# A change to a kernel

A Trainium2 kernel in raw Bass. Each change is traced through the code before it is run; then its result is given, and at the end why.

## The reference

~~~python
import numpy as np
import jax
import jax.numpy as jnp
def _softmax(x, axis=-1):
    return jax.nn.softmax(x, axis=axis)
def _gelu(x):
    return jax.nn.gelu(x, approximate=True)
def _silu(x):
    return jax.nn.silu(x)
def _sigmoid(x):
    return jax.nn.sigmoid(x)
def _layernorm(x, axis=-1, eps=1e-05):
    m = jnp.mean(x, axis=axis, keepdims=True)
    v = jnp.var(x, axis=axis, keepdims=True)
    return (x - m) / jnp.sqrt(v + eps)
def _scatter_add(tgt, idx, src, axis=0):
    return tgt.at[idx].add(src)
def _segment_sum(src, seg, n):
    return jax.ops.segment_sum(src, seg, n)
kernel_name = 'mk_gnn_preln_d2_gnn_r8_002305'
def setup_inputs(seed: int=0):
    np.random.seed(seed)
    _w = jnp.asarray
    def _rec_inputs():
        import jax
        import jax.numpy as jnp
        _gk = jax.random.key(seed)
        x = -0.0005121 + 1.001 * jax.random.normal(jax.random.fold_in(_gk, 1), (12500, 32), jnp.float32)
        src = jax.random.randint(jax.random.fold_in(_gk, 2), (200000,), 0, 12500, jnp.int32)
        dst = jax.random.randint(jax.random.fold_in(_gk, 3), (200000,), 0, 12500, jnp.int32)
        _o = jnp.argsort(dst, stable=True)
        src = src[_o]
        dst = dst[_o]
        edge_attr_32 = 0.000216709 + 1.00012 * jax.random.normal(jax.random.fold_in(_gk, 12), (200000, 32), jnp.float32)
        edge_attr_4 = 0.000714719 + 1.00021 * jax.random.normal(jax.random.fold_in(_gk, 13), (200000, 4), jnp.float32)
        return (x, src, dst, edge_attr_32, edge_attr_4)
    x, src, dst, edge_attr_32, edge_attr_4 = _rec_inputs()
    def _L0_gnn_setup():
        import jax, jax.numpy as jnp
        import numpy as np
        MUL = 8
        N_NODES = 12500
        N_EDGES = 100000
        EDGE_DIM = 32
        MLP_DIM = 64
        W_NUMEL = 4 * MUL * MUL
        ALPHA = 0.25
        C110 = 1.0 / np.sqrt(3.0)
        SI_SCALE = 1.0 / np.sqrt(MUL)
        key = jax.random.key(seed)
        ks = jax.random.split(key, 10)
        node_attr = jax.random.normal(ks[0], (N_NODES, 4 * MUL), dtype=jnp.float32)
        edge_index = jax.random.randint(ks[1], (2, N_EDGES), 0, N_NODES, dtype=jnp.int64)
        edge_sh = jax.random.normal(ks[2], (N_EDGES, 4), dtype=jnp.float32)
        edge_feat = jax.random.normal(ks[3], (N_EDGES, EDGE_DIM), dtype=jnp.float32)
        W1 = jax.random.normal(ks[4], (EDGE_DIM, MLP_DIM), dtype=jnp.float32) / np.sqrt(EDGE_DIM)
        b1 = jnp.zeros((MLP_DIM,), dtype=jnp.float32)
        W2 = jax.random.normal(ks[5], (MLP_DIM, W_NUMEL), dtype=jnp.float32) / np.sqrt(MLP_DIM)
        b2 = jnp.zeros((W_NUMEL,), dtype=jnp.float32)
        si_w0 = jax.random.normal(ks[6], (MUL, MUL), dtype=jnp.float32)
        si_w1 = jax.random.normal(ks[7], (MUL, MUL), dtype=jnp.float32)
        return {'node_attr': node_attr, 'edge_index': edge_index, 'edge_sh': edge_sh, 'edge_feat': edge_feat, 'W1': W1, 'b1': b1, 'W2': W2, 'b2': b2, 'si_w0': si_w0, 'si_w1': si_w1}
    _L0_gnn_all = _L0_gnn_setup()
    _L0_gnn_in = {k: v for k, v in _L0_gnn_all.items() if k in ('W1', 'b1', 'W2', 'b2', 'si_w0', 'si_w1')}
    del _L0_gnn_all
    def _L1_gnn_setup():
        import jax, jax.numpy as jnp
        import numpy as np
        N_NODES = 12500
        N_EDGES = 200000
        D_FEAT = 32
        key = jax.random.key(seed)
        k_feat, k_src, k_dst = jax.random.split(key, 3)
        feat = jax.random.normal(k_feat, (N_NODES, D_FEAT), dtype=jnp.float32)
        eps = jnp.zeros((1,), dtype=jnp.float32)
        edge_src = jax.random.randint(k_src, (N_EDGES,), 0, N_NODES, dtype=jnp.int32)
        edge_dst = jax.random.randint(k_dst, (N_EDGES,), 0, N_NODES, dtype=jnp.int32)
        return {'feat': feat, 'eps': eps, 'edge_src': edge_src, 'edge_dst': edge_dst}
    _L1_gnn_all = _L1_gnn_setup()
    _L1_gnn_in = {k: v for k, v in _L1_gnn_all.items() if k in ('eps',)}
    del _L1_gnn_all
    return {'x': x, 'src': src, 'dst': dst, 'edge_attr_32': edge_attr_32, 'edge_attr_4': edge_attr_4, 'L0_gnn_W1': _L0_gnn_in['W1'], 'L0_gnn_b1': _L0_gnn_in['b1'], 'L0_gnn_W2': _L0_gnn_in['W2'], 'L0_gnn_b2': _L0_gnn_in['b2'], 'L0_gnn_si_w0': _L0_gnn_in['si_w0'], 'L0_gnn_si_w1': _L0_gnn_in['si_w1'], 'L1_gnn_eps': _L1_gnn_in['eps']}
def reference(x, src, dst, edge_attr_32, edge_attr_4, L0_gnn_W1, L0_gnn_b1, L0_gnn_W2, L0_gnn_b2, L0_gnn_si_w0, L0_gnn_si_w1, L1_gnn_eps):
    import jax
    import jax.numpy as jnp
    def _L0_gnn_ref(node_attr, edge_index, edge_sh, edge_feat, W1, b1, W2, b2, si_w0, si_w1):
        import jax, jax.numpy as jnp
        import numpy as np
        MUL = 8
        N_NODES = 12500
        N_EDGES = 100000
        EDGE_DIM = 32
        MLP_DIM = 64
        W_NUMEL = 4 * MUL * MUL
        ALPHA = 0.25
        C110 = 1.0 / np.sqrt(3.0)
        SI_SCALE = 1.0 / np.sqrt(MUL)
        n = node_attr.shape[0]
        e = edge_sh.shape[0]
        h = jax.nn.relu(edge_feat @ W1 + b1)
        w = (h @ W2 + b2).reshape(e, 4, MUL, MUL)
        w_000, w_011, w_101, w_110 = (w[:, 0], w[:, 1], w[:, 2], w[:, 3])
        s = node_attr[:, :MUL]
        v = node_attr[:, MUL:].reshape(n, MUL, 3)
        src, dst = (edge_index[0], edge_index[1])
        s_e = s[src]
        v_e = v[src]
        sh0 = edge_sh[:, 0]
        sh1 = edge_sh[:, 1:4]
        m0 = ALPHA * (jnp.einsum('ei,eio->eo', s_e * sh0[:, None], w_000) + C110 * jnp.einsum('eim,em,eio->eo', v_e, sh1, w_110))
        m1 = ALPHA * (jnp.einsum('ei,em,eio->eom', s_e, sh1, w_011) + jnp.einsum('eim,eio->eom', v_e * sh0[:, None, None], w_101))
        out0 = jax.ops.segment_sum(m0, dst, num_segments=n)
        out1 = jax.ops.segment_sum(m1.reshape(e, MUL * 3), dst, num_segments=n).reshape(n, MUL, 3)
        out0 = out0 + SI_SCALE * (s @ si_w0)
        out1 = out1 + SI_SCALE * jnp.einsum('nim,io->nom', v, si_w1)
        return jnp.concatenate([out0, out1.reshape(n, MUL * 3)], axis=-1)
    def _L1_gnn_ref(feat, eps, edge_src, edge_dst):
        import jax, jax.numpy as jnp
        import numpy as np
        N_NODES = 12500
        N_EDGES = 200000
        D_FEAT = 32
        neigh = jax.ops.segment_sum(feat[edge_src], edge_dst, num_segments=feat.shape[0])
        return (1.0 + eps) * feat + neigh
    edge_index = jnp.stack([src, dst])
    h = jnp.maximum(_layernorm(x, axis=-1), 0.0)
    x = x + _L0_gnn_ref(h, edge_index, edge_attr_4, edge_attr_32, L0_gnn_W1, L0_gnn_b1, L0_gnn_W2, L0_gnn_b2, L0_gnn_si_w0, L0_gnn_si_w1)
    h = jnp.maximum(_layernorm(x, axis=-1), 0.0)
    x = x + _L1_gnn_ref(h, L1_gnn_eps, src, dst)
    return x
_drawn_inputs = setup_inputs
def setup_inputs(seed=0):
    import zlib
    import numpy as np
    out = dict(_drawn_inputs(seed))
    spreads = {'L0_gnn_b1': (0.0, 0.1), 'L0_gnn_b2': (0.0, 0.1)}
    factors = {}
    for name, (base, spread) in spreads.items():
        noise = np.random.default_rng([zlib.crc32(name.encode()), seed]).standard_normal(out[name].shape)
        drawn = base * np.exp(spread * noise) if base else spread * noise
        out[name] = jnp.asarray(drawn.astype(out[name].dtype))
    for name, factor in factors.items():
        out[name] = (out[name] * factor).astype(out[name].dtype)
    return out
~~~

## The kernel

This version passes the check below. Parts that the changes do not touch are left out, as marked.

~~~python
from contextlib import ExitStack
import numpy as np
import concourse.bass as bass
from concourse import mybir
from concourse.alu_op_type import AluOpType as ALU
F32 = mybir.dt.float32
I32 = mybir.dt.int32
BF16 = mybir.dt.bfloat16
F16 = mybir.dt.float16
ACT = mybir.ActivationFunctionType
AX = mybir.AxisListType
P = 128
N_NODES, D = 12500, 32
N_EDGES, D_EDGE, D_MLP, MUL = 200000, 32, 64, 8
SLOTS = -(-N_NODES // P)
NODES = SLOTS * P
TILES = 8
GROUP = TILES * P
QUAD = TILES // 2 * P
SUBS = P // D_EDGE
SUB = GROUP // SUBS
GROUPS = 2 * -(-N_EDGES // (2 * GROUP))
# ... lines 23 to 25 left out
PAIRS = GROUPS // 2
WIN = P
# ... lines 28 to 32 left out
TO_INTEGER = 1.5 * 2.0 ** 23
CHUNK = 16
# ... lines 35 to 41 stand in the diff
OUT_CHUNKS = -(-SLOTS // OUT_CHUNK)
SHARED = SLOTS // OUT_CHUNK
SPLIT = PARTS * D
SPAN = 12
BANK = 512
# ... lines 47 to 52 stand in the diff
FAR_COL, ANY_COL, BASE_COL, LO_COL = 2, 6, 7, 8
ROW = LO_COL + CTILES + CTILES % 2
PRE = 4
FIRST_PRE = 2
ONLINE = CTILES - PRE
SPOTS = (2, 2, 2, 2, 2, 2)
ROUNDS = 3 * PRE
# ... lines 60 to 66 left out
def online_before(i):
    if isinstance(i, int) and i < FIRST_PRE:
        return CTILES * i
    return ONLINE * i + FIRST_PRE * PRE
def windows_at(i):
    return len(online_tiles(i)) - 3
# ... lines 73 to 75 left out
def build(nc, x, src, src_gathered, dst_gathered, src_counted, dst_counted, dst_groups, dst_tiles, edge_t, sh, w1, b1, w2, b2, si0, si1, eps, out):
    table_1 = nc.dram_tensor("table_1", (NODES, D), F32).ap()
    table_2 = nc.dram_tensor("table_2", (NODES, SPLIT), BF16).ap()
    pre_table = nc.dram_tensor("pre_table", (PAIRS, P, PRE * COUNTED), BF16).ap()
    group_table = nc.dram_tensor("group_table", (PAIRS * ROW,), I32).ap()
    ctx = ExitStack()
    with ctx:
        def sb(name, shape, dt=F32):
            return ctx.enter_context(nc.sbuf_tensor(name, shape, dt))
        def ps(name, shape):
            return ctx.enter_context(nc.psum_tensor(name, shape, F32))
        def sem(name):
# ... lines 88 to 104 stand in the diff
            taken_split[0] = a + n
            return h_split[:, :, :].rearrange("p s d -> p (s d)").bitcast(F32)[:, a:a + n]
        dst_g = h_split[0:PAIRS, :, :].rearrange("p s d -> p (s d)").bitcast(I32)[:, 0:2 * GROUP]\
# ... lines 108 to 114 left out
        iota_i = sb("iota_i", [P, P], I32)
        neg_iota = sb("neg_iota", [P, P])
        identity = sb("identity", [P, P])
# ... lines 118 to 127 left out
        table = sb("table", [P, PAIRS, ROW], I32)
        flags = [sb(f"flags{k}", [1, PAIRS, 2]) for k in range(2)]
        fallback_flags = sb("fallback_flags", [1, PAIRS])
        fallback_upto = sb("fallback_upto", [1, PAIRS])
        fallback_rows = sb("fallback_rows", [1, PAIRS], I32)
        ones_row = sb("ones_row", [1, GROUPS])
# ... lines 134 to 146 stand in the diff
        is_key = [space_keys[:, b * COUNTED // 2:(b + 1) * COUNTED // 2].bitcast(BF16)
                  for b in range(KEYED)]
        taken = [0]
        def in_keys(*shape):
            a, n = taken[0], int(np.prod(shape))
            taken[0] = a + n
# ... lines 153 to 159 stand in the diff
        tile_mask = sb("tile_mask", [SPREAD, CTILES])
        tile_node = sb("tile_node", [SPREAD, CTILES])
        node_in_tile = sb("node_in_tile", [SPREAD, 1])
# ... lines 163 to 175 left out
        onehot_2 = [oh[:, :, :].rearrange("p t n -> p (t n)")[:, 0:GATHERED * WIN // 2].bitcast(BF16)
# ... lines 177 to 207 left out
        counts_ps = [b[:, :].rearrange("p (b n) -> p b n", n=BANK) for b in banks]
        nm_ps = [counts_ps[c // 3 % 2][:, c % 3, :] for c in range(len(STEPS) - 1)]
        win_bank = ps("win_bank", [P, BANK])
        win_ps = win_bank[:, 0:WIN]
        self_ps = [win_bank, ps("last_bank", [P, BANK])]
        counted_win_ps = win_bank[rows_of[1], WIN:2 * WIN]
# ... lines 214 to 221 stand in the diff
        s_group_out = sem("s_group_out")
        s_group_in = sem("s_group_in")
        s_si = sem("s_si")
        s_iota = sem("s_iota")
        s_iota_f = sem("s_iota_f")
        s_ident = sem("s_ident")
        s_zero = sem("s_zero")
# ... lines 229 to 233 left out
        s_flags = sem("s_flags")
        s_eps = sem("s_eps")
        s_base = sem("s_base")
        s_tables = sem("s_tables")
# ... lines 238 to 247 left out
        s_x3 = sem("s_x3")
# ... lines 249 to 259 left out
        s_onehot = [sem(f"s_onehot{k}") for k in range(2)]
# ... lines 261 to 272 left out
        s_acc = [sem(f"s_acc{k}") for k in range(2)]
        s_pre_keyed = sem("s_pre_keyed")
# ... lines 275 to 281 stand in the diff
        s_far_dst = [sem(f"s_far_dst{k}") for k in range(2)]
        s_far_onehot = [sem(f"s_far_onehot{k}") for k in range(2)]
# ... lines 284 to 286 left out
        s_iota_key = sem("s_iota_key")
        s_source_in = sem("s_source_in")
        s_source = sem("s_source")
        s_keys = sem("s_keys")
# ... lines 291 to 297 left out
        s_split = sem("s_split")
        s_keyed = sem("s_keyed")
# ... lines 300 to 307 stand in the diff
        s_counted_win = sem("s_counted_win")
# ... lines 309 to 311 left out
        def _(sp):
# ... lines 313 to 346 left out
            sp.dma_start(table[:, :, :].rearrange("p a b -> p (a b)"),
# ... lines 348 to 354 stand in the diff
                    loads(2 * i + j, i, j, False)
                if i - 1 >= FIRST_PRE:
# ... lines 357 to 364 left out
            for u in range(2):
# ... lines 366 to 372 stand in the diff
                             h_split[:, a:b, :]).then_inc(s_table[1], 16)
# ... lines 374 to 392 stand in the diff
                if c < SHARED:
# ... lines 394 to 397 left out
        def _(pool):
            pool.iota(iota_i[:, :], pattern=[[1, P]], base=0, channel_multiplier=0).then_inc(s_iota, 1)
# ... lines 400 to 486 left out
        def _(act):
# ... lines 488 to 534 left out
            def one_hot(g, j):
                if not (isinstance(g, int) and g == 0):
                    act.wait_ge(s_onehot[0], g)
                tiles = message_tiles(g)
# ... lines 539 to 555 left out
            def staging(i, u, spot):
                first = sum(SPOTS[0:spot])
                for r in range(first, first + SPOTS[spot]):
                    act.wait_ge(s_pre_mm, ROUNDS * (i - FIRST_PRE) + r + 1)
# ... lines 560 to 567 stand in the diff
                if j == 0 and (not isinstance(i, int) or i - 1 >= FIRST_PRE):
# ... lines 569 to 603 left out
            def middle(c):
                a, b = steps[c]
                act.wait_ge(s_rest, c + 1)
                act.activation(part[1][:, a:b, :], scratch[:, a:b, :], ACT.Copy).then_inc(s_middle, 1)
            n_steps = len(steps)
            for c in range(n_steps + 2):
# ... lines 610 to 613 left out
                if c < n_steps:
# ... lines 615 to 641 stand in the diff
            counts_out(0, 0)
            act.wait_ge(s_x3, n_steps)
            act.wait_ge(s_split, n_steps)
            for i in range(1, 4):
                counts_out(i, i % 2)
            with act.Fori(2, PAIRS // 2) as n:
# ... lines 648 to 655 stand in the diff
                    act.wait_ge(s_parts_add, PARTS * (c - 1))
                act.activation(parts_sb[c % 2].rearrange("p s r d -> p (s r d)"),
                               counts_ps[c % 2][:, 2, 0:BANK_SLOTS * SPLIT], ACT.Copy).then_inc(s_parts, 1)
        @block.tensor
        def _(pe):
# ... lines 661 to 663 left out
            def far_sums(k, i, j, rows, group, flag):
                with pe.If(flag):
# ... lines 666 to 672 left out
                    with pe.Fori(0, SLOTS) as w:
                        pe.wait_ge(s_far_onehot[k], done + w + 1)
                        pe.wait_ge(s_far_acc[k], done + w + 1)
                        tiles = message_tiles(group) if k == 0 else CTILES if j else GATHERED
# ... lines 677 to 800 left out
            pe.wait_ge(s_msg, GROUPS)
            pe.wait_ge(s_onehot[0], GROUPS)
            far_sums(0, PAIRS - 1, 1, msg[1], GROUPS - 1, flag)
            pe.wait_ge(s_acc[0], GROUPS - 1)
            window_sums(0, msg[1], onehot[1], LAST_TILES)
            pe.wait_ge(s_acc[0], GROUPS)
            pe.wait_ge(s_pre_staged, ROUNDS * (PAIRS - FIRST_PRE))
            to_node_major()
# ... lines 809 to 835 stand in the diff
                pe.matmul(counted_win_ps, counted_sb[u][:, :], place[u][:, :], start=True, stop=True)\
                  .then_inc(s_counted_win, 1)
            def second_layer(i, n, u):
                phase = online_before(i if isinstance(i, int) else FIRST_PRE + u)
                for k in range(len(online_tiles(i))):
# ... lines 841 to 846 left out
                    for b in range(3):
                        mm = pe.matmul(counts_ps[(phase + k) % 2][:, b, 0:BANK_KEYS], is_part[b4][:, :],
                                       is_key[b4][:, b * BANK_KEYS:(b + 1) * BANK_KEYS],
                                       start=True, stop=True)
# ... lines 851 to 858 stand in the diff
                        if not isinstance(i, int) or i >= 1:
                            pe.wait_ge(s_acc[1], i)
                        if not isinstance(i, int) or i >= 3:
                            pe.wait_ge(s_counted_acc, i - 2)
                        if not isinstance(i, int) or i >= 2:
                            pe.wait_ge(s_counted_sb, i - 1)
# ... lines 865 to 870 left out
            pe.wait_ge(s_nm_add[0], len(STEPS) - 1)
# ... lines 872 to 889 stand in the diff
        @block.vector
        def _(dve):
            def mean(c, a, b):
                dve.tensor_reduce(stat[:, 0, a:b], x_nm[:, a:b, :], AX.X, ALU.add).then_inc(s_mean, 1)
            def center(c, a, b):
                dve.wait_ge(s_mean, c + 1)
                dve.scalar_tensor_tensor(
                    out=h_nm[:, a:b, :], in0=stat[:, 0, a:b].unsqueeze(2).broadcast_to([P, b - a, D]),
                    scalar=-1.0 / D, in1=x_nm[:, a:b, :], op0=ALU.mult, op1=ALU.add).then_inc(s_centered, 1)
# ... lines 899 to 969 left out
            dve.tensor_tensor(base_flag[:, ANY_COL:ANY_COL + 1],
                              base_flag[:, FAR_COL + 2:FAR_COL + 3],
                              base_flag[:, FAR_COL + 3:FAR_COL + 4], ALU.max).then_inc(s_base, 1)
# ... lines 973 to 978 left out
            dve.tensor_scalar(w2_sb[:, 2 * MUL * MUL:], w2_sb[:, 2 * MUL * MUL:], ALPHA, None, ALU.mult)\
               .then_inc(s_w2, 1)
            dve.tensor_scalar(one_plus_eps[:, :], eps_gin[:, :], 1.0, None, ALU.add).then_inc(s_eps, 1)
# ... lines 982 to 988 stand in the diff
                with dve.If(flag):
                    done = dve.value_load(far_rounds[k][0:1, bass.ds(group, 1)], min_val=0,
                                          max_val=GROUPS * SLOTS)
                    tiles = TILES if k == 0 else CTILES if j else GATHERED
                    away = far[:, 0:tiles]
                    if k == 1 and j == 1:
                        nodes = dst_c[:, bass.ds(i * CTILES, CTILES)]
                        dve.tensor_scalar(away, key[:, bass.ds(i * CTILES, CTILES)], -1.0, None,
# ... lines 997 to 1003 stand in the diff
                    dve.scalar_tensor_tensor(out=away, in0=nodes, scalar=1.0,
                                             in1=away, op0=ALU.add, op1=ALU.mult)
# ... lines 1006 to 1034 left out
            def messages(g, i, j, first):
# ... lines 1036 to 1093 left out
                add = None if isinstance(g, int) and g == 0 else \
# ... lines 1095 to 1100 left out
                if add is not None:
                    add()
                dve.wait_ge(s_p_sh, g + 1)
                dve.wait_ge(s_sum_a, g + 1)
# ... lines 1105 to 1139 stand in the diff
                dve.tensor_scalar(tile_below[:, :], tile_iota[:, :], float(SPAN), None, ALU.is_lt)
                dve.drain()
# ... lines 1142 to 1149 left out
                dve.tensor_reduce(column[:, :], of_tile_sb[:, :, :], AX.X, ALU.add)
                dve.drain()
                dve.scalar_tensor_tensor(out=column[:, :], in0=column[:, :], scalar=node_in_tile[:, :],
# ... lines 1153 to 1171 stand in the diff
                    dve.tensor_tensor(in_pairs(offset), in_pairs(dst_c[:, :]),
# ... lines 1173 to 1179 stand in the diff
                    dve.tensor_scalar(keys, keys, -1.0, None, ALU.add).then_inc(s_keys, 1)
            dve.wait_ge(s_source, 4)
            def pre_keyed(i, u, half):
                starts = [min(s for s in range(6) if sum(SPOTS[0:s + 1]) > 3 * t) for t in range(PRE)]
                if half == 0:
                    if not isinstance(i, int) or i >= FIRST_PRE + 2:
                        dve.wait_ge(s_pre_mm, ROUNDS * (i - FIRST_PRE - 1))
                    dve.tensor_tensor(
                        pre_part[u][:, :, :], iota_part[:, :].unsqueeze(1).broadcast_to([P, PRE, P]),
                        src_part[:, bass.ds(i * CTILES, PRE)].unsqueeze(2).broadcast_to([P, PRE, P]),
                        ALU.is_equal).then_inc(s_pre_keyed, 1)
                for t in range(PRE):
                    if (starts[t] >= 2) == bool(half):
                        if not isinstance(i, int) or i >= FIRST_PRE + 1:
                            dve.wait_ge(s_pre_mm, ROUNDS * (i - FIRST_PRE - 1) + 3 * (t + 1))
                        dve.tensor_scalar(pre_key[t], iota_key[:, :], key[:, bass.ds(i * CTILES + t, 1)],
# ... lines 1196 to 1203 stand in the diff
                pre_keyed(FIRST_PRE, 0, half)
            with dve.Fori(1, PAIRS // 2 - 1) as n:
# ... lines 1206 to 1246 left out
            for c in range(n_steps + 1):
# ... lines 1248 to 1256 left out
                if c == 0:
                    dve.wait_ge(s_pre_out, 16 * (PAIRS - FIRST_PRE))
# ... lines 1259 to 1261 left out
                    scaled(FIRST + c - 1, *steps[c - 1])
            dve.wait_ge(s_gathered_in, 16)
# ... lines 1264 to 1270 stand in the diff
                if isinstance(i, int) and i == 0:
# ... lines 1272 to 1282 stand in the diff
                    i, u, k = i + 1, 1 - u, k - len(tiles)
                phase = online_before(i if isinstance(i, int) else FIRST_PRE + u)
                tile, b4, column_of = online_before(i) + k, (phase + k) % KEYED, CTILES * i + online_tiles(i)[k]
                if not (isinstance(i, int) and tile < KEYED):
                    dve.wait_ge(s_counts_mm, tile - KEYED + 1)
                dve.tensor_scalar(is_part[b4][:, :], iota_part[:, :], src_part[:, bass.ds(column_of, 1)],
# ... lines 1289 to 1294 stand in the diff
                dve.tensor_scalar(place[u][:, :], iota_part[0:SPREAD, :],
                                  column[:, bass.ds(i - 2, 1)], None, ALU.is_equal).then_inc(s_place, 1)
            def add_gathered(i, base):
                dve.wait_ge(s_win[1], i + 1)
                window = acc[1][:, bass.ds(base, WIN)]
                dve.tensor_tensor(window, window, win_ps[rows_of[1], :], ALU.add).then_inc(s_acc[1], 1)
            def add_counted(i, base):
                dve.wait_ge(s_counted_win, i - 1)
                window = acc[1][:, bass.ds(base, WIN)]
                dve.tensor_tensor(window, window, counted_win_ps, ALU.add).then_inc(s_counted_acc, 1)
            def base_of(i, j):
                return dve.value_load(table[0:1, i, j:j + 1], min_val=0, max_val=NODES - 1)
            def second_layer(i, u):
                old = not isinstance(i, int) or i >= 2
                for t in range(len(online_tiles(i))):
# ... lines 1310 to 1312 left out
                    if t < len(HALVES):
# ... lines 1314 to 1319 stand in the diff
                                dve.wait_ge(s_counted_acc, i - 2)
                            if not isinstance(i, int) or i >= 1:
                                dve.wait_ge(s_acc[1], i)
                            far_windows(1, i, 0, 2 * i)
                            far_windows(1, i, 1, 2 * i + 1)
                    if t == windows_at(i) + 2:
                        if not isinstance(i, int) or i >= 3:
                            dve.wait_ge(s_counted_acc, i - 2)
# ... lines 1328 to 1330 left out
                        if old:
                            dve.wait_ge(s_acc[1], i + 1)
# ... lines 1333 to 1339 left out
            dve.wait_ge(s_keys, 6)
# ... lines 1341 to 1349 stand in the diff
                for u in range(2):
# ... lines 1351 to 1353 left out
            for i in (PAIRS, PAIRS + 1):
                dve.wait_ge(s_counted_acc, i - 2)
# ... lines 1356 to 1416 left out
~~~

## The check

Each version is built for the chip and then run in the instruction-level simulator with its race detector on. The run must end, and the outputs must be finite and agree with the reference within bounds. A version can fail by a data race, a semaphore race, a deadlock, NaN or inf, wrong values, a read of memory that it has not written, or a refusal by the build. The simulator fills memory that was never written with NaN and refuses most reads of bytes that still belong to an earlier tile.

## Change 1, to the kernel above

~~~diff
--- before.py
+++ after.py
@@ -35,7 +35,7 @@
 CHUNKS = -(-SLOTS // CHUNK)
 PARTS = 3
 STEPS = [0, 16, 32, 48, 64, 80, 92, SLOTS]
-FIRST_STEPS = [0, SLOTS // 8 * 4, SLOTS]
+FIRST_STEPS = [0, 48, 80, SLOTS]
 FIRST = len(FIRST_STEPS) - 1
 BANK_SLOTS = 5
 OUT_CHUNK = 3 * BANK_SLOTS
@@ -47,6 +47,7 @@
 SLOTS_BANK = -(-SLOTS // 3)
 BANK_KEYS = SLOTS_BANK * SPAN
 COUNTED = 3 * BANK_KEYS
+COUNTED_SLOTS = 3 * SLOTS_BANK
 GATHERED = 6
 CTILES = 2 * TILES - GATHERED
 SPREAD = CTILES * SPAN
@@ -88,17 +89,17 @@
             return ctx.enter_context(nc.semaphore(name))
         x_nm = sb("x_nm", [P, SLOTS, D])
         by_node = lambda ap: ap.rearrange("p (s d) -> p s d", d=D)
-        space_nodes = sb("space_nodes", [P, 2 * SLOTS * D])
-        space_edges = sb("space_edges", [P, max(CTILES * COUNTED // 2, 5120)])
+        space_nodes = sb("space_nodes", [P, max(2 * SLOTS * D, COUNTED_SLOTS * P // 2)])
+        space_edges = sb("space_edges", [P, max(COUNTED_SLOTS * P // 2, 5120)])
         h_nm = by_node(space_nodes[:, 0:SLOTS * D])
-        scratch = by_node(space_nodes[:, SLOTS * D:])
-        counts = [space[:, 0:CTILES * COUNTED // 2].bitcast(BF16)
-                  .rearrange("p (t s n) -> p t s n", t=CTILES, n=SPAN)
+        scratch = by_node(space_nodes[:, SLOTS * D:2 * SLOTS * D])
+        counts = [space[:, 0:COUNTED_SLOTS * P // 2].bitcast(BF16)
+                  .rearrange("p (s c) -> p s c", c=P)
                   for space in (space_edges, space_nodes)]
         h_split = sb("h_split", [P, SLOTS, SPLIT], BF16)
         part = [h_split[:, :, n * D:(n + 1) * D] for n in range(PARTS)]
         staged = [space_nodes[:, u * PRE * COUNTED // 2:(u + 1) * PRE * COUNTED // 2].bitcast(BF16)
-                  .rearrange("p (t n) -> p t n", t=PRE) for u in range(2)]
+                  .rearrange("p (s t n) -> p s t n", t=PRE, n=SPAN) for u in range(2)]
         taken_split = [0]
         def in_split(n):
             a = taken_split[0]
@@ -134,13 +135,18 @@
         far_upto = [sb(f"far_upto{k}", [1, GROUPS]) for k in range(2)]
         past = sb("past", [PAIRS, 2])
         far_rounds = [sb(f"far_rounds{k}", [1, GROUPS], I32) for k in range(2)]
-        dst_i = sb("dst_i", [P, GROUPS * TILES], I32)
-        neg_loc = sb("neg_loc", [P, GROUPS * TILES])
+        places = sb("places", [P, max(2 * GROUPS * TILES, 2 * PAIRS * GATHERED + PRE * COUNTED // 2)])
+        neg_loc = places[:, 0:GROUPS * TILES]
+        dst_i = places[:, GROUPS * TILES:2 * GROUPS * TILES].bitcast(I32)
+        dst_2 = places[:, PAIRS * GATHERED:2 * PAIRS * GATHERED].bitcast(I32)
+        pre_sb = places[:, 2 * PAIRS * GATHERED:2 * PAIRS * GATHERED + PRE * COUNTED // 2].bitcast(BF16)\
+            .rearrange("p (s c) -> p s c", c=PRE * SPAN)
         src_c = sb("src_c", [P, PAIRS * CTILES], I32)
         dst_c = sb("dst_c", [P, PAIRS * CTILES], I32)
         src_part = sb("src_part", [P, PAIRS * CTILES + PRE + AHEAD])
         key = sb("key", [P, PAIRS * CTILES + PRE + AHEAD])
         iota_part = sb("iota_part", [P, P], F16)
+        neg_iota_16 = sb("neg_iota_16", [P, P], F16)
         iota_key = sb("iota_key", [P, COUNTED], F16)
         is_part = [sb(f"is_part{b}", [P, P], BF16) for b in range(KEYED)]
         space_keys = sb("space_keys", [P, KEYED * COUNTED // 2])
@@ -153,7 +159,6 @@
             dims = " ".join(f"d{k}" for k in range(len(shape)))
             sizes = {f"d{k}": v for k, v in enumerate(shape)}
             return space_keys[:, a:a + n].rearrange(f"p ({dims}) -> p {dims}", **sizes)
-        counted_t = sb("counted_t", [SPLIT, SPREAD])
         counted_sb = [sb(f"counted_sb{u}", [SPREAD, SPLIT]) for u in range(2)]
         tile_iota = sb("tile_iota", [SPREAD, CTILES], I32)
         tile_below = sb("tile_below", [SPREAD, CTILES])
@@ -214,8 +219,7 @@
         last_bank = self_ps[1]
         far_ps = [win_bank[rows_of[0], WIN:2 * WIN], win_ps[rows_of[1], :]]
         pre_ps = [banks[0][:, 2 * BANK:2 * BANK + BANK_KEYS], last_bank[:, 0:BANK_KEYS]]
-        counted_ps = last_bank[0:SPLIT, 0:SPREAD]
-        turned_ps = win_bank[0:SPREAD, 2 * WIN:2 * WIN + SPLIT]
+        counted_ps = last_bank[:, 0:SPLIT]
         s_x = sem("s_x")
         s_weights = sem("s_weights")
         s_dst = sem("s_dst")
@@ -275,7 +279,9 @@
         s_pre_mm = sem("s_pre_mm")
         s_pre_staged = sem("s_pre_staged")
         s_pre_out = sem("s_pre_out")
-        s_pre_in = [sem(f"s_pre_in{u}") for u in range(2)]
+        s_pre_in = [sem(f"s_pre_in{q}") for q in range(3)]
+        s_pre_copied = sem("s_pre_copied")
+        s_pads = sem("s_pads")
         s_gathered_in = sem("s_gathered_in")
         s_started = sem("s_started")
         s_far_done = sem("s_far_done")
@@ -300,8 +306,6 @@
         s_counts_mm = sem("s_counts_mm")
         s_counts_out = sem("s_counts_out")
         s_counted = sem("s_counted")
-        s_counted_t = sem("s_counted_t")
-        s_turned = sem("s_turned")
         s_counted_sb = sem("s_counted_sb")
         s_counted_acc = sem("s_counted_acc")
         s_place = sem("s_place")
@@ -348,7 +352,7 @@
                          group_table.partition_broadcast(P)).then_inc(s_group_in, 16)
             def pre_out(i, u):
                 sp.wait_ge(s_pre_staged, ROUNDS * (i - FIRST_PRE + 1))
-                sp.dma_start(pre_table[i, :, :], staged[u][:, :, :].rearrange("p t n -> p (t n)"))\
+                sp.dma_start(pre_table[i, :, :], staged[u][:, :, :, :].rearrange("p s t n -> p (s t n)"))\
                   .then_inc(s_pre_out, 16)
             for i in range(1, 4):
                 for j in range(2):
@@ -366,7 +370,7 @@
                 sp.wait_ge(s_z[0][u], 16 * (TILES * (PAIRS - 1) + message_tiles(2 * PAIRS - 2 + u)))
                 sp.dma_start(idx[u][:, 0:GATHERED], src_gathered[u, :, :]).then_inc(s_idx[1][u], 16)
             sp.wait_ge(s_acc[0], GROUPS)
-            sp.dma_start(dst_i[:, 0:PAIRS * GATHERED], dst_gathered).then_inc(s_gathered_in, 16)
+            sp.dma_start(dst_2, dst_gathered).then_inc(s_gathered_in, 16)
             for c, (a, b) in enumerate(zip(STEPS, STEPS[1:])):
                 sp.wait_ge(s_split, c + 1)
                 sp.dma_start(table_2.rearrange("(p s) d -> p s d", s=SLOTS)[:, a:b, :],
@@ -374,19 +378,26 @@
             def idx_in(i, u, gathers):
                 sp.wait_ge(s_z[1][u], 16 * GATHERED * gathers)
                 sp.dma_start(idx[u][:, 0:GATHERED], src_gathered[i, :, :]).then_inc(s_idx[1][u], 16)
-            def pre_in(i, u):
-                sp.wait_ge(s_counted, i - 1)
-                sp.dma_start(counts[u][:, 0:PRE, :, :].rearrange("p t s n -> p (t s n)"),
-                             pre_table[i, :, :]).then_inc(s_pre_in[u], 16)
+            def pre_in(i):
+                for q in range(3):
+                    if not isinstance(i, int) or i > FIRST_PRE:
+                        sp.wait_ge(s_pre_copied, 3 * (i - FIRST_PRE - 1) + q + 1)
+                    rows = slice(SLOTS_BANK * q, SLOTS_BANK * (q + 1))
+                    sp.dma_start(pre_sb[:, rows, :],
+                                 pre_table[i, :, BANK_KEYS * PRE * q:BANK_KEYS * PRE * (q + 1)])\
+                      .then_inc(s_pre_in[q], 16)
             idx_in(2, 0, 1)
             sp.wait_ge(s_pre_out, 16 * (PAIRS - FIRST_PRE))
-            with sp.Fori(1, PAIRS // 2 - 1) as n:
+            for u in range(2):
+                idx_in(3 + u, 1 - u, 1 + u)
+                pre_in(2 + u)
+            with sp.Fori(2, PAIRS // 2 - 1) as n:
                 for u in range(2):
                     idx_in(2 * n + u + 1, 1 - u, n + u)
-                    pre_in(2 * n + u, u)
+                    pre_in(2 * n + u)
             idx_in(PAIRS - 1, 1, PAIRS // 2 - 1)
             for i in range(PAIRS - 2, PAIRS):
-                pre_in(i, i % 2)
+                pre_in(i)
             for c in range(OUT_CHUNKS):
                 a, b = c * OUT_CHUNK, min((c + 1) * OUT_CHUNK, SLOTS)
                 sp.wait_ge(s_nm_add[1], c + 1)
@@ -560,8 +571,9 @@
                     if r == 0 and (not isinstance(i, int) or i >= FIRST_PRE + 2):
                         act.wait_ge(s_pre_out, 16 * (i - FIRST_PRE - 1))
                     t, b = divmod(r, 3)
-                    act.activation(staged[u][:, t, b * BANK_KEYS:(b + 1) * BANK_KEYS],
-                                   pre_ps[(ROUNDS * u + r) % 2], ACT.Copy).then_inc(s_pre_staged, 1)
+                    act.activation(staged[u][:, b * SLOTS_BANK:(b + 1) * SLOTS_BANK, t, :],
+                                   pre_ps[(ROUNDS * u + r) % 2].rearrange("p (s n) -> p s n", n=SPAN),
+                                   ACT.Copy).then_inc(s_pre_staged, 1)
             def group(i, u, j):
                 pre = not isinstance(i, int) or i >= FIRST_PRE
                 hidden(2 * i + j, False)
@@ -615,27 +627,21 @@
                     squares(FIRST + c, *steps[c])
                 if 0 <= c - 1 < n_steps:
                     high(c - 1)
-            def counted_out(i):
+            def counted_out(i, u):
                 act.wait_ge(s_counted, i - 1)
-                if not isinstance(i, int) or i >= 3:
-                    act.wait_ge(s_turned, i - 2)
-                act.activation(counted_t[:, :], counted_ps, ACT.Copy).then_inc(s_counted_t, 1)
-            def turned_out(i, u):
-                act.wait_ge(s_turned, i - 1)
                 if not isinstance(i, int) or i >= 4:
                     act.wait_ge(s_counted_win, i - 3)
-                act.activation(counted_sb[u][:, :], turned_ps, ACT.Copy).then_inc(s_counted_sb, 1)
+                act.activation(counted_sb[u][:, :], counted_ps[0:SPREAD, :], ACT.Copy).then_inc(s_counted_sb, 1)
             def counts_out(i, u):
                 old = not isinstance(i, int) or i >= 2
                 if old:
-                    counted_out(i)
+                    counted_out(i, u)
                 for k, t in enumerate(online_tiles(i)):
-                    if k == windows_at(i) and old:
-                        turned_out(i, u)
                     act.wait_ge(s_counts_mm, online_before(i) + k + 1)
                     act.activation(
-                        counts[u][:, t, :, :].rearrange("p (b s) n -> p b (s n)", b=3),
-                        counts_ps[(online_before(i if isinstance(i, int) else FIRST_PRE + u) + k) % 2][:, :, 0:BANK_KEYS],
+                        counts[u][:, :, t * SPAN:(t + 1) * SPAN].rearrange("p (b s) n -> p b s n", b=3),
+                        counts_ps[(online_before(i if isinstance(i, int) else FIRST_PRE + u) + k) % 2][:, :, 0:BANK_KEYS]
+                        .rearrange("p b (s n) -> p b s n", n=SPAN),
                         ACT.Copy).then_inc(s_counts_out, 1)
             act.wait_ge(s_w_mm, 2 * GROUPS)
             act.wait_ge(s_onehot[0], GROUPS)
@@ -648,8 +654,7 @@
                 for u in range(2):
                     counts_out(2 * n + u, u)
             for u in range(2):
-                counted_out(PAIRS + u)
-                turned_out(PAIRS + u, u)
+                counted_out(PAIRS + u, u)
             for c in range(SHARED):
                 act.wait_ge(s_nm[1], c + 1)
                 if c >= 2:
@@ -809,27 +814,15 @@
             def counted_sums(i, u, k):
                 if k == 1:
                     pe.wait_ge(s_counts_out, online_before(i))
-                    if isinstance(i, int):
-                        if i - 1 >= FIRST_PRE:
-                            pe.wait_ge(s_pre_in[1 - u], 16 * ((i - 1) // 2))
-                    elif u == 0:
-                        pe.wait_ge(s_pre_in[1], 8 * i - 16)
-                    else:
-                        pe.wait_ge(s_pre_in[0], 8 * i - 8)
+                    if not isinstance(i, int) or i - 1 >= FIRST_PRE:
+                        pe.wait_ge(s_pre_copied, 3 * (i - FIRST_PRE))
                     if not isinstance(i, int) or i >= 2:
-                        pe.wait_ge(s_counted_t, i - 1)
+                        pe.wait_ge(s_counted_sb, i - 1)
                 for s in piece(i, k):
-                    mm = pe.matmul(counted_ps.rearrange("d (t n) -> d t n", n=SPAN), h_split[:, s, :],
-                                   counts[1 - u][:, :, s, :],
+                    mm = pe.matmul(counted_ps, counts[1 - u][:, s, :], h_split[:, s, :],
                                    start=(s == 0), stop=(s == SLOTS - 1))
                 if k == len(online_tiles(i)) - 1:
                     mm.then_inc(s_counted, 1)
-            def turned(i):
-                pe.wait_ge(s_counted_t, i - 1)
-                pe.wait_ge(s_acc[1], i)
-                if not isinstance(i, int) or i >= 3:
-                    pe.wait_ge(s_counted_acc, i - 2)
-                pe.transpose(turned_ps, counted_t[:, :], identity[0:SPLIT, 0:SPLIT]).then_inc(s_turned, 1)
             def counted_window(i, u):
                 pe.wait_ge(s_counted_sb, i - 1)
                 pe.wait_ge(s_place, i - 1)
@@ -851,8 +844,6 @@
                     mm.then_inc(s_counts_mm, 1)
                     if k >= 1 and (not isinstance(i, int) or i >= 1):
                         counted_sums(i, u, k)
-                    if k == windows_at(i) - 1 and (not isinstance(i, int) or i >= 2):
-                        turned(i)
                     if k == windows_at(i):
                         pe.wait_ge(s_z[1][u], 16 * GATHERED * (n + 1))
                         pe.wait_ge(s_onehot[1], len(HALVES) * (i + 1))
@@ -872,18 +863,17 @@
             pe.wait_ge(s_hid, 2 * GROUPS)
             pe.wait_ge(s_split, len(STEPS) - 1)
             for i in range(4):
+                pe.wait_ge(s_pads, min(i + 1, 2))
                 second_layer(i, i // 2, i % 2)
             with pe.Fori(2, PAIRS // 2) as n:
                 for u in range(2):
                     second_layer(2 * n + u, n, u)
             for k in range(1, ONLINE):
                 counted_sums(PAIRS, 0, k)
-            turned(PAIRS)
+            pe.wait_ge(s_acc[1], PAIRS)
             pe.wait_ge(s_counted_acc, PAIRS - 2)
             counted_window(PAIRS, 0)
             pe.wait_ge(s_counted_acc, PAIRS - 1)
-            pe.wait_ge(s_counted_t, PAIRS)
-            pe.transpose(turned_ps, counted_t[:, :], identity[0:SPLIT, 0:SPLIT]).then_inc(s_turned, 1)
             counted_window(PAIRS + 1, 1)
             pe.wait_ge(s_counted_acc, PAIRS)
             parts_to_node_major()
@@ -982,7 +972,36 @@
             dve.wait_ge(s_iota, 3)
             dve.tensor_scalar(neg_iota[:, :], iota_i[:, :], -1.0, None, ALU.mult).then_inc(s_iota_f, 1)
             dve.tensor_copy(iota_part[:, :], iota_i[:, :]).then_inc(s_iota_key, 1)
+            dve.tensor_scalar(neg_iota_16[:, :], iota_i[:, :], -1.0, None, ALU.mult).then_inc(s_iota_key, 1)
             dve.tensor_copy(iota_key[:, :], iota_key_i).then_inc(s_iota_key, 1)
+            dve.wait_ge(s_group_in, 16)
+            dve.tensor_tensor(neg_loc[:, :].rearrange("p (g j t) -> p g j t", j=2, t=TILES),
+                              table[:, :, 0:2].unsqueeze(3).broadcast_to([P, PAIRS, 2, TILES]),
+                              dst_i[:, :].rearrange("p (g j t) -> p g j t", j=2, t=TILES),
+                              ALU.subtract).then_inc(s_tables, 1)
+            for k in range(2):
+                dve.tensor_scalar(flags[k][:, :, :],
+                                  table[0:1, :, FAR_COL + 2 * k:FAR_COL + 2 * k + 2],
+                                  float(SLOTS), None, ALU.mult).then_inc(s_flags, 1)
+            dve.tensor_scalar(fallback_flags[:, :], table[0:1, :, FAR_COL + 3], float(16 * CTILES),
+                              None, ALU.mult).then_inc(s_flags, 1)
+            dve.wait_ge(s_flags, 3)
+            dve.wait_ge(s_eps, 5)
+            row = [f[:, :, :].rearrange("p a b -> p (a b)") for f in flags]
+            for k in range(2):
+                dve.tensor_tensor_scan(far_upto[k][:, :], ones_row[:, :], row[k], 0.0,
+                                       ALU.mult, ALU.add).then_inc(s_flags, 1)
+            dve.tensor_tensor_scan(fallback_upto[:, :], ones_row[:, 0:PAIRS], fallback_flags[:, :],
+                                   0.0, ALU.mult, ALU.add).then_inc(s_flags, 1)
+            dve.wait_ge(s_flags, 6)
+            for k in range(2):
+                dve.tensor_tensor(far_rounds[k][:, :], far_upto[k][:, :], row[k], ALU.subtract)\
+                   .then_inc(s_tables, 1)
+            dve.tensor_tensor(fallback_rows[:, :], fallback_upto[:, :], fallback_flags[:, :],
+                              ALU.subtract).then_inc(s_tables, 1)
+            dve.wait_ge(s_tables, 4)
+            dve.wait_ge(s_iota_f, 1)
+            dve.wait_ge(s_zero, 4)
             def far_windows(k, i, j, group):
                 flag = dve.value_load(table[0:1, i, FAR_COL + 2 * k + j:FAR_COL + 2 * k + j + 1],
                                       min_val=0, max_val=1)
@@ -997,7 +1016,7 @@
                                           ALU.is_le).then_inc(s_far_dst[k], 1)
                     else:
                         at = i if k else group
-                        nodes = dst_i[:, bass.ds(at * tiles, tiles)]
+                        nodes = (dst_2 if k else dst_i)[:, bass.ds(at * tiles, tiles)]
                         dve.tensor_scalar(away, neg_loc[:, bass.ds(at * tiles, tiles)],
                                           float(-WIN), None, ALU.is_le).then_inc(s_far_dst[k], 1)
                     dve.drain()
@@ -1105,35 +1124,6 @@
                 dve.tensor_tensor(
                     out_m[:, :, 0:3 * MUL].rearrange("p t (m o) -> p t m o", m=3),
                     sm[:, :, 0:3, :], ps[:, :, :, :], ALU.add).then_inc(s_msg, 1)
-            def tables():
-                dve.wait_ge(s_group_in, 16)
-                dve.tensor_tensor(neg_loc[:, :].rearrange("p (g j t) -> p g j t", j=2, t=TILES),
-                                  table[:, :, 0:2].unsqueeze(3).broadcast_to([P, PAIRS, 2, TILES]),
-                                  dst_i[:, :].rearrange("p (g j t) -> p g j t", j=2, t=TILES),
-                                  ALU.subtract).then_inc(s_tables, 1)
-                for k in range(2):
-                    dve.tensor_scalar(flags[k][:, :, :],
-                                      table[0:1, :, FAR_COL + 2 * k:FAR_COL + 2 * k + 2],
-                                      float(SLOTS), None, ALU.mult).then_inc(s_flags, 1)
-                dve.tensor_scalar(fallback_flags[:, :], table[0:1, :, FAR_COL + 3], float(16 * CTILES),
-                                  None, ALU.mult).then_inc(s_flags, 1)
-                dve.wait_ge(s_flags, 3)
-                dve.wait_ge(s_eps, 5)
-                row = [f[:, :, :].rearrange("p a b -> p (a b)") for f in flags]
-                for k in range(2):
-                    dve.tensor_tensor_scan(far_upto[k][:, :], ones_row[:, :], row[k], 0.0,
-                                           ALU.mult, ALU.add).then_inc(s_flags, 1)
-                dve.tensor_tensor_scan(fallback_upto[:, :], ones_row[:, 0:PAIRS], fallback_flags[:, :],
-                                       0.0, ALU.mult, ALU.add).then_inc(s_flags, 1)
-                dve.wait_ge(s_flags, 6)
-                for k in range(2):
-                    dve.tensor_tensor(far_rounds[k][:, :], far_upto[k][:, :], row[k], ALU.subtract)\
-                       .then_inc(s_tables, 1)
-                dve.tensor_tensor(fallback_rows[:, :], fallback_upto[:, :], fallback_flags[:, :],
-                                  ALU.subtract).then_inc(s_tables, 1)
-                dve.wait_ge(s_tables, 4)
-                dve.wait_ge(s_iota_f, 1)
-                dve.wait_ge(s_zero, 4)
             keys = key[:, 0:PAIRS * CTILES]
             in_pairs = lambda ap: ap.rearrange("p (i t) -> p i t", t=CTILES)
             def columns():
@@ -1153,19 +1143,21 @@
                                          in1=table[0:SPREAD, :, BASE_COL], op0=ALU.add, op1=ALU.subtract)\
                    .then_inc(s_column, 1)
             def key_steps(g):
-                dve.wait_ge(s_keys, 2 * g)
                 if g == 0:
+                    dve.scalar_tensor_tensor(out=keys, in0=src_part[:, 0:PAIRS * CTILES], scalar=-float(SLOTS), in1=keys,
+                                             op0=ALU.mult, op1=ALU.add).then_inc(s_source, 1)
+                else:
+                    dve.wait_ge(s_keys, 2 * g - 2)
+                if g == 1:
                     dve.wait_ge(s_counted_in, 16)
                     dve.scalar_tensor_tensor(
                         out=in_pairs(offset), in0=in_pairs(dst_c[:, :]), scalar=1.0,
                         in1=table[:, :, LO_COL:LO_COL + CTILES], op0=ALU.add, op1=ALU.subtract).then_inc(s_keys, 1)
-                    dve.scalar_tensor_tensor(out=keys, in0=src_part[:, 0:PAIRS * CTILES], scalar=-float(SLOTS), in1=keys,
-                                             op0=ALU.mult, op1=ALU.add).then_inc(s_source, 1)
                     dve.wait_ge(s_keys, 1)
                     dve.wait_ge(s_source, 5)
                     dve.scalar_tensor_tensor(out=keys, in0=keys, scalar=float(SPAN), in1=offset,
                                              op0=ALU.mult, op1=ALU.add).then_inc(s_keys, 1)
-                if g == 1:
+                if g == 2:
                     dve.scalar_tensor_tensor(out=keys, in0=offset, scalar=float(SPAN + 1), in1=keys,
                                              op0=ALU.is_lt, op1=ALU.mult).then_inc(s_keys, 1)
                     dve.wait_ge(s_keys, 3)
@@ -1173,7 +1165,7 @@
                                       table[:, :, BASE_COL:BASE_COL + 1].broadcast_to([P, PAIRS, CTILES]),
                                       ALU.subtract)\
                        .then_inc(s_keys, 1)
-                if g == 2:
+                if g == 3:
                     dve.scalar_tensor_tensor(out=keys, in0=offset, scalar=float(WIN), in1=keys,
                                              op0=ALU.is_lt, op1=ALU.mult).then_inc(s_keys, 1)
                     dve.wait_ge(s_keys, 5)
@@ -1196,8 +1188,6 @@
                                           None, ALU.is_equal).then_inc(s_pre_keyed, 1)
             for g in range(4):
                 messages(g, g // 2, g % 2, g == 0)
-                if g == 0:
-                    tables()
                 key_steps(g)
             columns()
             for half in range(2):
@@ -1264,7 +1254,7 @@
             dve.wait_ge(s_onehot[0], GROUPS)
             dve.tensor_tensor(neg_loc[:, 0:PAIRS * GATHERED].rearrange("p (i t) -> p i t", t=GATHERED),
                               table[:, :, 0:1].broadcast_to([P, PAIRS, GATHERED]),
-                              dst_i[:, 0:PAIRS * GATHERED].rearrange("p (i t) -> p i t", t=GATHERED),
+                              dst_2.rearrange("p (i t) -> p i t", t=GATHERED),
                               ALU.subtract).then_inc(s_tables, 1)
             def one_hot(i, u, q):
                 a, b = HALVES[q]
@@ -1272,11 +1262,10 @@
                     dve.wait_ge(s_tables, 5)
                 if q == 0 and not isinstance(i, int):
                     dve.wait_ge(s_win[1], i - 1)
-                dve.tensor_tensor(
-                    onehot_2[u][:, a:b, :],
-                    neg_iota[:, :].unsqueeze(1).broadcast_to([P, b - a, WIN]),
-                    neg_loc[:, bass.ds(i * GATHERED + a, b - a)].unsqueeze(2).broadcast_to([P, b - a, WIN]),
-                    ALU.is_equal).then_inc(s_onehot[1], 1)
+                for t in range(a, b):
+                    same = dve.tensor_scalar(onehot_2[u][:, t, :], neg_iota_16[:, :],
+                                             neg_loc[:, bass.ds(i * GATHERED + t, 1)], None, ALU.is_equal)
+                same.then_inc(s_onehot[1], 1)
             def keyed(i, u, k):
                 tiles = online_tiles(i)
                 if k >= len(tiles):
@@ -1289,6 +1278,12 @@
                                   None, ALU.is_equal).then_inc(s_keyed, 1)
                 dve.tensor_scalar(is_key[b4], iota_key[:, :], key[:, bass.ds(column_of, 1)],
                                   None, ALU.is_equal).then_inc(s_keyed, 1)
+            def pre_copy(i, u, q):
+                if q == 0:
+                    dve.wait_ge(s_counted, i - 1)
+                dve.wait_ge(s_pre_in[q], 16 * (i - FIRST_PRE + 1))
+                rows = slice(SLOTS_BANK * q, SLOTS_BANK * (q + 1))
+                dve.tensor_copy(counts[u][:, rows, 0:PRE * SPAN], pre_sb[:, rows, :]).then_inc(s_pre_copied, 1)
             def place_counted(i, u):
                 if not isinstance(i, int) or i >= 4:
                     dve.wait_ge(s_counted_win, i - 3)
@@ -1314,6 +1309,8 @@
                         one_hot(i, u, t)
                     if t == 0 and old:
                         place_counted(i, u)
+                    if 1 <= t < 4 and old:
+                        pre_copy(i, u, t - 1)
                     if t == windows_at(i) + 1:
                         with dve.If(flag):
                             if not isinstance(i, int) or i >= 3:
@@ -1341,9 +1338,13 @@
             dve.wait_ge(s_column, 1)
             dve.wait_ge(s_w_mm, 2 * GROUPS)
             dve.wait_ge(s_onehot[0], GROUPS)
+            dve.memset(counts[0][:, :, SPREAD:P], 0.0).then_inc(s_pads, 1)
             for t in range(AHEAD):
                 keyed(0, 0, t)
             second_layer(0, 0)
+            dve.wait_ge(s_x3, n_steps)
+            dve.wait_ge(s_split, n_steps)
+            dve.memset(counts[1][:, :, SPREAD:P], 0.0).then_inc(s_pads, 1)
             for i in range(1, 4):
                 second_layer(i, i % 2)
             with dve.Fori(2, PAIRS // 2) as n:
~~~

### Trace

1. Hunks in order.
- `FIRST_STEPS` gets three steps, so `FIRST` goes from 2 to 3.
- `COUNTED_SLOTS` is added; `space_nodes`, `space_edges`, `counts` and `staged` are re-laid.
- `places` replaces `dst_i` and `neg_loc` and also holds `dst_2` and `pre_sb`; `neg_iota_16` is added; `counted_t` goes.
- `counted_ps` becomes `last_bank[:, 0:SPLIT]`; `turned_ps` goes.
- `s_pre_in` has three entries; `s_pre_copied` and `s_pads` are added; `s_counted_t` and `s_turned` go.
- SP: `pre_out`, `dst_2` load, `pre_in` in thirds, first loop trip unrolled.
- ACT: `staging`, `counted_out`, `counts_out`; `turned_out` goes.
- PE: `counted_sums` operands swapped, `turned` removed, `s_pads` waits.
- DVE: `tables` moved earlier, `key_steps` shifted, per-tile `one_hot`, `pre_copy`, two pad memsets.

2. Sizes. SLOTS = 98, PAIRS = 98, GROUPS = 196, SLOTS_BANK = 33, BANK_KEYS = 396, COUNTED = 1188, CTILES = 10, SPREAD = 120, SPLIT = 96, COUNTED_SLOTS = 99. `space_nodes` goes 6272 to 6336 floats, `space_edges` 5940 to 6336, `places` is max(3136, 3552) = 3552 against 3136, `neg_iota_16` adds 256 bytes and `counted_t` returns 480. Growth is 3280 bytes per partition. The total cannot be formed, because many allocations are left out.

3. Do the layouts agree? `counts` is 12672 bf16 = 99 x 128. A key is slot*12+offset, so bank b holds slots 33b to 33b+32. `counts_out` splits 396 into (33, 12) and writes columns 12t to 12t+11 of those slots. `staged` is (s t n) = 99 x 4 x 12 = 4752. `pre_in` third q takes 396*4*q = 1584q, and 33 rows of 48 are 1584. Columns 0 to 47 come from `pre_copy` (for pairs 0 and 1 from ACT), 48 to 119 from ACT for tiles 4 to 9, and 120 to 127 from the memsets. No column lacks a writer.

4. Is the swapped matmul right? Stationary `counts[1 - u][:, s, :]` is [128,128], moving `h_split[:, s, :]` is [128,96], and both are bf16. As the TensorE page of the Trainium skill states, the result is lhsT.T @ rhs, here [128,96] with row t*12+n. That is what the removed transpose produced. `counted_ps[0:SPREAD, :]` fills the [120,96] `counted_sb`. The width of 96 floats fits one bank, and nothing else opens a group in `last_bank` then.

5. Can `counted_ps` be overwritten while ACT reads it? `counted_sums(i)` at k = 1 waits `s_counted_sb` >= i-1, which is `counted_out(i)`. That one waits `s_counted` >= i-1 (PE trip i-1) and `s_counted_win` >= i-3. At i = 2: counted_sb >= 1, counted >= 1, no window wait. At i = 98: counted_sb >= 97, counted >= 97, window >= 95. No cycle appears. PE and ACT therefore alternate on that bank, as the PSUM page requires.

6. Which waits left with `turned`? It waited `s_acc[1]` >= i and `s_counted_acc` >= i-2 before touching `win_bank`. In `second_layer`, printed lines still wait both, and `s_counted_sb` >= i-1, at `windows_at(i)`. At the tail, `pe.wait_ge(s_acc[1], PAIRS)` replaces the removed one, and `s_counted_acc` >= 96 then 97 remain. `counted_window(99)` waits `s_counted_sb` >= 98, which `counted_out(99)` supplies after `s_counted` >= 98.

7. `pre_in` and `pre_copy`. Pair 2: the DMAs bring each `s_pre_in[q]` to 16, and `pre_copy(2,0,q)` waits 16*(2-1) = 16. It raises `s_pre_copied` to 1, 2, 3. `pre_in(3)` waits 3*0+q+1, so each third is reloaded only after its copy. Pair 50: `pre_in` waits 142, 143, 144 and the copies wait 784. Pair 97: 283 to 285 and 1536. Only one DMA per semaphore is in flight, so the DMA page's shared-semaphore hazard does not arise. PE waits 3*(i-2): 3 at i = 3, 288 at i = 98, exactly all the copies.

8. Does `pre_copy` overwrite live counts? Third 0 waits `s_counted` >= i-1, the end of the sums of pair i-2, which used the same buffer. PE can reach that: DVE has finished trip i-1, with its keys, one-hots and window add. SP cannot close a cycle either. `pre_in(3)` blocks SP after `idx_in(4, 0, 2)`, while DVE trip 2 needs only indices already requested. The unrolled SP trip calls idx 3 and 4 with gathers 1 and 2, as n = 1 did.

9. Aliasing in `places`. `neg_loc` covers 0 to 1567, `dst_i` 1568 to 3135, `dst_2` 588 to 1175, `pre_sb` 1176 to 3551. The `dst_2` DMA and, later on SP, `pre_in(2)` follow `sp.wait_ge(s_acc[0], GROUPS)`. A first-layer one-hot feeds PE, then the DVE add, then `s_acc[0]`, so layer-one readers are done. Layer-two `neg_loc` uses 0 to 587 only, disjoint from `dst_2` and `pre_sb`. `far_windows(1, i, 0, ...)` picks `dst_2`.

10. Pads. The memset of `counts[0]` follows the DVE waits on `s_w_mm` 392 and `s_onehot[0]` 196 and DVE's own window adds. The memset of `counts[1]` waits `s_x3` and `s_split`, the same waits ACT makes before `counts_out(1)`, and DVE already waited for every `s_pre_out`. PE waits `s_pads` 1, then 2 before trip 1. DVE reaches the second after its trip 0, whose last wait is on PE trip 0. ACT needs no pad to drain trip 0. No cycle, provided AHEAD does not exceed KEYED, whose values are left out.

11. `key_steps`. g = 0 raises `s_source` to 5; g = 1 waits `s_keys` 0 and makes 1, 2; g = 2 waits 2 and makes 3, 4; g = 3 waits 4 and makes 5, 6. The old wait for 6 at g = 3 is gone, and the VectorE page warns that a same-engine read after write can be stale. `columns()` runs `dve.drain()` before `pre_keyed` reads `key`, which closes it.

12. `s_iota_key` now counts three. No wait on it is printed; a wait for 2 would no longer cover `iota_key`. Its printed uses come after the drains in `columns()`, so those reads stay ordered.

13. Moved `tables`. It reads `dst_i` after only `s_group_in` in printed lines; the wait on `s_dst` lies in a left-out line. SP issues the table load before its `range(1, 4)` loop, so no message group is visibly needed first. `s_zero` and `s_eps` come from left-out Pool lines.

14. `one_hot`: fp16 -0 to -127 is exact, the scalar is fp32 [P,1], and only the last of the half increments. VectorE is strict FIFO by the Trainium skill, with a drain between operations, and `s_onehot[1]` still gains one per half.

15. `pre_in` pairs a [128,33,48] destination with a [128,1584] source. Element counts and order agree; whether the builder wants equal ranks is not printed.

16. Weighing: no fault is established. The riskiest new access is `pre_copy` into `counts[u]`, closed by `dve.wait_ge(s_counted, i - 1)` and by PE's `s_pre_copied` wait. The remaining risks are the rank of that DMA, space, the left-out `s_dst` wait and the new count of `s_iota_key`. The forecast is a pass.

Verdict before the run: it passes the check (chance of passing: 73 in 100).

### Result

The version passed the check. It also gave the right result on a Trainium2 chip.

## Why change 1 passed

A near version produced NaN or inf:

~~~text
NonfiniteError: space_edges has 4 nan elements, 0.0244140625%
~~~

From that version to this one:

~~~diff
--- before.py
+++ after.py
@@ -282,4 +282,5 @@
         s_pre_in = [sem(f"s_pre_in{q}") for q in range(3)]
         s_pre_copied = sem("s_pre_copied")
+        s_pads = sem("s_pads")
         s_gathered_in = sem("s_gathered_in")
         s_started = sem("s_started")
@@ -863,4 +864,5 @@
             pe.wait_ge(s_split, len(STEPS) - 1)
             for i in range(4):
+                pe.wait_ge(s_pads, min(i + 1, 2))
                 second_layer(i, i // 2, i % 2)
             with pe.Fori(2, PAIRS // 2) as n:
@@ -1337,7 +1339,11 @@
             dve.wait_ge(s_w_mm, 2 * GROUPS)
             dve.wait_ge(s_onehot[0], GROUPS)
+            dve.memset(counts[0][:, :, SPREAD:P], 0.0).then_inc(s_pads, 1)
             for t in range(AHEAD):
                 keyed(0, 0, t)
             second_layer(0, 0)
+            dve.wait_ge(s_x3, n_steps)
+            dve.wait_ge(s_split, n_steps)
+            dve.memset(counts[1][:, :, SPREAD:P], 0.0).then_inc(s_pads, 1)
             for i in range(1, 4):
                 second_layer(i, i % 2)
~~~

The easiest place to break is the new stationary operand. Its matmul, `pe.matmul(counted_ps, counts[1 - u][:, s, :], h_split[:, s, :],`, reads all 128 columns of a slot. ACT and `pre_copy` fill only columns 0 to 119, since SPREAD is 120. Before the change, `counts` was the moving operand, with 10 tiles of 12 columns and no spare ones.

The two memsets of `[:, :, SPREAD:P]` fill columns 120 to 127. `pe.wait_ge(s_pads, min(i + 1, 2))` holds PE until the first is done, and holds trip 1 until both are.

The near version lacks those lines, and its message names `space_edges`, which holds `counts[0]`. Four elements at 0.0244140625% means 16384 in all, one 128 x 128 slot. The eight unfilled columns of a slot are 8 x 128 = 1024 elements and only four are NaN, so the four are likely first-layer leftovers read as bf16; which slot was read is not printed.

The message names the buffer and the count but no instruction; the count fits this matmul's operand, so the rule read from it is that the simulator refuses NaN in a matmul operand, even where its result is dropped. `counted_ps[0:SPREAD, :]` never reads rows 120 to 127, and each stationary column feeds only its own output row. On a chip the near version's NaN would likely stay in those rows; not run.

The second memset also waits `s_x3` and `s_split`, so that it does not clear `space_nodes` early.

The trace in hindsight. The forecast was right. Step 3 assigned columns 120 to 127 to the memsets, and step 10 ordered both memsets before PE; those two decided it, though step 16 ranked `pre_copy` as the riskiest access.

Step 13 is false in "`s_zero` and `s_eps` come from left-out Pool lines": a printed DVE line, `dve.tensor_scalar(one_plus_eps[:, :], eps_gin[:, :], 1.0, None, ALU.add).then_inc(s_eps, 1)`, raises `s_eps`.

The recounted sizes and semaphore values hold. Step 4's "nothing else opens a group in `last_bank` then" rested partly on left-out lines, as did steps 12 and 13.

The pass settles for the build the space of step 2 and the unequal ranks of step 15, and for the run the `s_dst` and `s_iota_key` doubts.

To carry over. When a change makes a buffer the stationary operand and widens its rows to 128 columns, check that every padding column is written and waited for before the first matmul, even if its output rows are never read.
